# A change to a kernel

A Trainium2 kernel in raw Bass. Each change is traced through the code before it is run; then its result is given, and at the end why.

## The inputs

From the reference program:

~~~python
kernel_name = 'mk_xattn_ffn_d1_seqx_r4_076a68'
~~~

The reference program's inputs, by name, type and shape:

~~~text
x: float32 [4, 512, 1024]
ctx_4096: float32 [4, 64, 1024]
L0_xattn_Wq: float32 [1536, 1024]
L0_xattn_Wk: float32 [384, 1024]
L0_xattn_Wv: float32 [384, 1024]
L0_xattn_Wo: float32 [1024, 1536]
L0_ffn_gate_w: float32 [1024, 8]
L0_ffn_up_w: float32 [1024, 2048]
L0_ffn_down_w: float32 [2048, 1024]
L0_ffn_fc1_w: float32 [1024, 512]
L0_ffn_fc2_w: float32 [512, 1024]
L0_ffn_expert_w: float32 [512, 512]
L0_ffn_ln_gamma: float32 [1024]
L0_ffn_ln_beta: float32 [1024]
~~~

## The kernel

This version passes the check below. Parts that the changes do not touch are left out, as marked.

~~~python
import concourse.bass as bass
from concourse import mybir
from contextlib import ExitStack
def xattn_ffn_kernel(nc, x, ctx, wqkv, wo, gate_w, up_w, down_w, fc1_w, fc2_w, expert_w, gamma, beta, out):
    f32 = mybir.dt.float32
    f32r = mybir.dt.float32r
    ALU = mybir.AluOpType
    ACT = mybir.ActivationFunctionType
    AX = mybir.AxisListType
    P = 128
    B, S, D = x.shape
    C = ctx.shape[2] // B
# ... lines 13 to 19 left out
    F = up_w.shape[0] * P
# ... lines 21 to 25 left out
    ST = S // P
    NT = T // P + 1
    QC, KC = E // P, KVE // P
    FC, LC = F // P, L // P
    NB = S
# ... lines 31 to 44 left out
    with es:
        SLOT = 2 * D
        MM = es.enter_context(nc.sbuf_tensor("operands", [P, 22 * SLOT + 1024], f32r))
        SF = es.enter_context(nc.sbuf_tensor("staging", [P, 6656], f32))
        ident = es.enter_context(nc.sbuf_tensor("ident", [P, P], f32))
        sm = es.enter_context(nc.sbuf_tensor("small", [P, 344], f32))
        PS = es.enter_context(nc.psum_tensor("psum", [P, 8, NB], f32))
# ... lines 52 to 74 left out
        def sem(name, credit=0):
            s = es.enter_context(nc.semaphore(name))
            credits[name] = (s, credit)
            return s
        def past(s, v):
            return s, v + credits[s.name][1]
        idle = es.enter_context(nc.semaphore("idle"))
        def parts3(e, o, lh, ll, rh, rl, first, last):
            e.matmul(o, lh, rh, start=first, stop=False)
            e.matmul(o, lh, rl, start=False, stop=False)
            return e.matmul(o, ll, rh, start=False, stop=last)
        ph_start = sem("constants_ready")
        LN_CHAIN = 18
        rt_ps, nt_ps = PS[:, 7, 0:ST], PS[:, 7, 8:8 + ST]
        nmean = sm[:, 340:344]
        def norm_z(tag, xn, last_free, first=(6, 7), tiles=False):
            def banks(b):
                return first if isinstance(b, int) and b == 0 else (6, 7)
            def z_bank(b, k):
                return PS[:, banks(b)[k % len(banks(b))], :]
# ... lines 95 to 157 left out
            def act_scale(e, t):
                e.wait_ge(*past(ch, LN_CHAIN))
                e.wait_ge(*past(cx, (t + 1) // 2))
                e.activation(xn[:, t, :], xn[:, t, :], ACT.Copy, scale=rstd[:, t:t + 1]).then_inc(zn, 1)
# ... lines 162 to 164 left out
            def pe_t(e, b, k):
# ... lines 166 to 168 left out
                for t in range(ST):
                    m = e.transpose(z_bank(b, k)[:, t * P:(t + 1) * P], xn[:, t, k * P:(k + 1) * P], ident[:])
                m.then_inc(zt, 1)
            def act_hi(e, b, k):
# ... lines 173 to 177 left out
                e.activation(zhi[:, k, :], z_bank(b, k), ACT.Copy).then_inc(zh, 1)
# ... lines 179 to 182 left out
        def mm_groups(e, b, groups, lo_sem, wait_bank, slot_of, done, slot_ready=None, after_group=None, free=None, pe_t=None):
            for g, chunks in enumerate(groups):
# ... lines 185 to 188 left out
                for k in range(DK):
                    if g == 0:
                        e.wait_ge(*past(lo_sem, b * DK + k + 1))
                    for c, ch in enumerate(chunks):
# ... lines 193 to 198 left out
                        m = parts3(e, PS[:, 3 * (g % 2) + c, :], wh, wl, zhi[:, k, :], zlo[:, k, :], k == 0, k == DK - 1)
# ... lines 200 to 254 left out
        def raw_high(e, n):
            e.wait_ge(*past(r_ld[ring(n)], 16 * ring_use(n) + 16))
            e.activation(raw_parts(n)[0], raw_half(n), ACT.Copy).then_inc(w_hia, 1)
# ... lines 258 to 261 left out
        def c_bank(n):
            return PS[:, n, 0:BC] if n < KC else PS[:, n, 0:KVE]
# ... lines 264 to 298 left out
        def p0_pe(e):
            for c in range(KC):
                for k in range(DK):
# ... lines 302 to 307 left out
                    m = parts3(e, c_bank(c), wh, wl, ch, cl, k == 0, k == DK - 1)
# ... lines 309 to 313 left out
            for hf in range(2):
                for t in range(2):
                    for k in range(hf * DK // 2, (hf + 1) * DK // 2):
# ... lines 317 to 321 left out
                        m = parts3(e, c_bank(KC + t), ch, cl, v_w[0][:, k], v_w[1][:, k], k == 0, k == DK - 1)
                        if k == DK - 1:
                            m.then_inc(c_mm, 1)
        def p0_act(e):
            def staged_hi(n):
                e.wait_ge(*past(c_mm, n + 1))
                e.activation(c_stage[n][0], c_bank(n), ACT.Copy).then_inc(c_sh, 1)
# ... lines 329 to 331 left out
            e.activation(sm[:, 336:337], ident[:, 0:1], ACT.Sqrt)
# ... lines 333 to 397 left out
        def a_pe(e):
            def body(b, last):
# ... lines 400 to 411 left out
                for t in range(ST):
# ... lines 413 to 418 left out
                    for k in range(DK):
                        zt_ = [z[:, k, t * P:(t + 1) * P] for z in (zhi, zlo)]
                        m = parts3(e, PS[:, 3 * ((g + 1) % 2) + c, 0:KVE], zt_[0], zt_[1],
# ... lines 422 to 436 left out
        def a_bank(n):
            if n < NQK:
                return PS[:, 3 * (n // 3 % 2) + n % 3, :]
            t = n - NQK
            return PS[:, 3 * ((t // 2 + 1) % 2) + t % 2, 0:KVE]
# ... lines 442 to 445 left out
        def a_hi_out(e, b, n):
# ... lines 447 to 450 left out
            e.activation(stage[r][0][:, 0:w], a_bank(n), ACT.Copy, scale=a_scale(n)).then_inc(a_sh, 1)
# ... lines 452 to 469 left out
        def a_act(e):
            def body(b, last):
                for n in range(A_EV):
# ... lines 473 to 476 left out
                            a_hi(e, b + 1, k)
                    a_hi_out(e, b, n)
                    if n == A_EV - 3 and last:
                        e.wait_ge(*past(ph_start, 2))
                        e.activation(sm[:, 336:337], ident[:, 0:1], ACT.Exp)
                if not last:
                    a_hi(e, b + 1, DK - 1)
            with e.Fori(0, B - 1) as b:
                body(b, False)
            body(B - 1, True)
        def a_dve(e):
            def body(b, last):
                for n in range(A_EV):
                    if n == 9 and not last:
                        a_norm(e, b + 1)
                    if n == A_EV - 1 and not last:
                        for k in range(DK - 1):
                            a_lo(e, b + 1, k)
                    a_lo_out(e, b, n)
                    if last and NQK <= n < A_EV - 1:
                        b_dve_first(e, n - NQK + 1)
                if not last:
                    a_lo(e, b + 1, DK - 1)
            with e.Fori(0, B - 1) as b:
                body(b, False)
            body(B - 1, True)
        def a_stored(e, b, n):
            for r in range(RS):
                e.wait_ge(*past(a_st[r], 32 * (b * a_uses(A_EV)[r] + a_uses(n)[r])))
        NG = B * KV
        NH = NG * G
        KT = NT * P
        VW = P
        QB, KB, PB, VB = 0, 4 * SLOT, Z0, Z0 + 2 * NT * S
        WO0 = 6
        qp = [[mmf(QB + (2 * p + i) * G * S, G * S, HD + 1) for i in range(2)] for p in range(2)]
        kp = [[mmf(KB + (2 * p + i) * KT, KT, HD + 1) for i in range(2)] for p in range(2)]
        vp = [[mmf(VB + (2 * p + i) * NT * VW, NT * VW).rearrange("p (j d) -> p j d", j=NT) for i in range(2)] for p in range(2)]
        pt = [[mmf(PB + (2 * j + i) * S, S) for i in range(2)] for j in range(NT)]
        assert QB + 4 * G * S <= KB and KB + 4 * KT <= WO0 * SLOT and VB + 4 * NT * VW + 2 * P <= 22 * SLOT
        pst = [SF[:, r * S:(r + 1) * S] for r in range(3)]
        ou = [SF[:, (3 + r) * S:(4 + r) * S] for r in range(7)] + [SF[:, 12 * S:13 * S]]
        rb = [raw(mmf(GWO + r * S, S, HD)) for r in range(2)]
        s4 = [sm[:, 296 + ST * r:296 + ST * (r + 1)] for r in range(2)]
        r4 = [sm[:, 304 + ST * r:304 + ST * (r + 1)] for r in range(2)]
        wo_raw = SF[:, 5 * D:6 * D]
        rowst = [mmf(VB + 4 * NT * VW + r * P, P, ST) for r in range(2)]
        nm = [sm[:, 80 + ST * r:80 + ST * (r + 1)] for r in range(2)]
        TH = T // 2
        su, su_first = (PS[:, k:k + 2, :].rearrange("p b n -> p (b n)")[:, NB - TH:NB + TH] for k in (0, 6))
        s_bank = [PS[:, k, :] for k in (3, 4, 5, 7)]
        b_qk = [[sem(f"b_qk_{n}_loaded{p}") for n in ("hi", "lo")] for p in range(2)]
        b_vl = [sem(f"b_v_loaded{p}") for p in range(2)]
        b_cst = sem("b_constants")
        b_S, b_mx = sem("b_max_scores"), sem("b_max", 1)
        b_rt, b_rw = sem("b_row_transposed", 2), sem("b_row_copied", 1)
        b_row = [sem(f"b_row_placed{r}", 16) for r in range(2)]
        b_st, b_ex = sem("b_scores"), sem("b_exp", 3)
        b_lw, b_ad = sem("b_fifth_tile_low_copied"), sem("b_fifth_tile_added")
# ... lines 536 to 542 stand in the diff
        b_os = [sem(f"b_o_stored{r}", 16) for r in range(2 * G)]
        wo_ld, wo_hi, wo_lo = sem("wo_loaded"), sem("wo_hi"), sem("wo_lo", 1)
        NI = NG // 2
        NWO = QC // 2
        def head(i, o):
# ... lines 548 to 553 stand in the diff
            return (i, o - k) if o >= k else (i - 1, o - k + 2 * G)
        def place(o):
            return (o // G) % 2, o % G
        def b_load_q(e, g, p, i):
            e.dma_start(raw(qp[p][i][0:HD, :]).rearrange("p (h s) -> p h s", h=G),
                        q_d[i][bass.ds(g * (G * HD), G * HD), :].rearrange("(h p) s -> p h s", p=HD)).then_inc(b_qk[p][i], 16)
        def b_load_k(e, g, p, i):
            w = T if i else KT
            e.dma_start(raw(kp[p][i][0:HD, 0:w]), k_d[i][bass.ds(g * HD, HD), 0:w]).then_inc(b_qk[p][i], 16)
        def b_load_v(e, g, p):
            for i in range(2):
                e.dma_start(raw(vp[p][i][:, 0:ST, 0:HD]),
                            v_d[i][bass.ds(g * T, S), :].rearrange("(j p) d -> p j d", p=P)).then_inc(b_vl[p], 16)
        def b_load_vc(e, g, p):
            for i, to in ((0, vp[p][0][0:C]), (0, vp[p][0][C:P]), (1, vp[p][1][0:C])):
                e.dma_start(raw(to[:, ST, 0:HD]), v_d[i][bass.ds(g * T + S, C), :]).then_inc(b_vl[p], 16)
        def b_sp_eng(e):
            def row_in(i, o):
                p, a = place(o)
                r = o % 2
                e.wait_ge(*past(b_rw, head(i, o) + 1))
                e.sem_inc(idle, 1)
                e.dma_start(raw(qp[p][0][HD:HD + 1, a * S:(a + 1) * S]).rearrange("o (u s) -> o u s", u=ST),
                            raw(rowst[r])).then_inc(b_row[r], 16)
            def turn(i, o):
                r = o % 2
                e.wait_ge(*past(b_oe, head(i, o) + 1))
                e.sem_inc(idle, 1)
                e.dma_start(s4[r], ou[o][HD:HD + 1, :].rearrange("o (p c) -> o p c", c=ST)).then_inc(b_s4[r], 16)
            def put_recip(i, o):
                r = o % 2
                e.wait_ge(*past(b_rcp, head(i, o) + 1))
                e.sem_inc(idle, 1)
                e.dma_start(sum_row(i, o).rearrange("(p c) -> p c", c=ST), r4[r]).then_inc(b_rs[r], 16)
            def spread(i, o):
                r = o % 2
                e.wait_ge(*past(b_rs[r], 16 * nth(i, o, 2) + 16))
                e.sem_inc(idle, 1)
                e.wait_ge(*past(b_om, head(i, o) - 1))
                e.sem_inc(idle, 1)
                e.dma_start(rb[r], sum_row(i, o).partition_broadcast(HD)).then_inc(b_bc[r], 16)
            def store(i, o):
                e.wait_ge(*past(b_om, head(i, o) + 1))
                e.sem_inc(idle, 1)
                e.dma_start(o_d[bass.ds(head(i, o) * HD, HD), :], ou[o][0:HD, :]).then_inc(b_os[o], 16)
            def body(i, last, first=False):
                for hh in range(2 * G):
                    if not (last and hh + 2 >= 2 * G):
                        row_in(i, hh + 2)
                    if not (first and hh < 1):
                        turn(*before(i, hh, 1))
                    if not (first and hh < 3):
                        spread(*before(i, hh, 3))
                    if not (first and hh < 5):
                        store(*before(i, hh, 5))
                    p, a = place(hh)
                    g = i * 2 + p
                    if a == 0 and not (first and p == 0) and not (last and p == 1):
                        e.wait_ge(*past(b_st, g * (G * NT)))
# ... lines 613 to 618 left out
                    if not (first and hh < 2):
                        put_recip(*before(i, hh, 2))
                    if a == 2 and not (last and p == 1):
                        e.wait_ge(*past(b_pt, g * (G * NT)))
# ... lines 623 to 667 left out
        def b_pool(e):
            def lo(i, o, j):
                k = {0: 1, 2: 2, 4: 3}[j]
                e.wait_ge(*past(b_hia, head(i, o) * 3 + k))
                if j < ST:
                    e.tensor_tensor(pt[j][1], pst[j // 2], raw(pt[j][0]), ALU.subtract).then_inc(b_lop, 1)
                else:
                    e.tensor_tensor(pt[j][0][C:P], pst[j // 2][0:C], raw(pt[j][0][0:C]), ALU.subtract).then_inc(b_lop, 1)
            def scale(i, o):
                r = o % 2
                e.wait_ge(*past(b_bc[r], 16 * nth(i, o, 2) + 16))
                e.wait_ge(*past(b_oe, head(i, o) + 1))
                e.tensor_tensor(ou[o][0:HD, :], ou[o][0:HD, :], rb[r], ALU.mult).then_inc(b_om, 1)
# ... lines 681 to 684 left out
            def body(i, last, with_wo, first=False):
                for hh in range(2 * G):
                    if first and hh < 3:
                        e.wait_ge(*past(b_lop, hh * 3 + 2))
                    elif first and hh < 5:
                        e.wait_ge(*past(wo_lo, hh - 2))
                    else:
                        e.wait_ge(*past(b_om, head(i, hh) - 4))
                    lo(i, hh, 4)
                    e.wait_ge(*past(b_lop, head(i, hh) * 3 + 3))
                    if not (last and hh + 1 >= 2 * G):
                        lo(i, hh + 1, 0)
                        lo(i, hh + 1, 2)
                    if with_wo and hh % G >= 2:
                        wo_low(i, hh // G, hh % G - 2)
                    if last and hh == G + 1:
                        c_units_lo(e, 0, (0, 1))
                    if last and hh == 2 * G - 1:
                        c_units_lo(e, 0, (2, 3))
                    if not (first and hh < 4):
                        scale(*before(i, hh, 4))
            e.wait_ge(*past(a_acc, (B - 1) * A_EV + 9))
            for p in range(2):
                fill(e, p * 5, kp[p][0][HD:HD + 1, 0:T], 1.0)
                fill(e, p * 5 + 1, kp[p][0][HD:HD + 1, T:KT], 0.0)
                fill(e, p * 5 + 2, kp[p][1][HD:HD + 1, :], 0.0)
                fill(e, p * 5 + 3, kp[p][1][0:HD, T:KT], 0.0)
                fill(e, p * 5 + 4, qp[p][1][HD:HD + 1, :], 0.0)
            e.wait_ge(*past(a_acc, B * A_EV))
            for p in range(2):
                fill(e, 10 + p * 6, vp[p][0][:, 0:ST, HD:VW], 1.0)
                fill(e, 11 + p * 6, vp[p][0][0:C, ST, HD:VW], 1.0)
                fill(e, 12 + p * 6, vp[p][0][C:P, ST, HD:VW], 1.0)
                fill(e, 13 + p * 6, vp[p][1][:, 0:ST, HD:VW], 0.0)
                fill(e, 14 + p * 6, vp[p][1][0:C, ST, HD:VW], 0.0)
                fill(e, 15 + p * 6, vp[p][1][C:P, ST, :], 0.0)
            e.wait_ge(*past(b_cst, N_CST))
            lo(0, 0, 0)
            lo(0, 0, 2)
            body(0, False, True, True)
            with e.Fori(1, NWO) as i:
                body(i, False, True)
            with e.Fori(NWO, NI - 1) as i:
                body(i, False, False)
            body(NI - 1, True, False)
            for o in range(2 * G - 4, 2 * G - 1):
                scale(NI - 1, o)
            c_units_lo(e, 1, (0, 1))
            scale(NI - 1, 2 * G - 1)
        N_CST = 22
        def wo_part(i, q, off):
            if isinstance(i, int):
                return mmf((WO0 + 2 * i + q) * SLOT + off, NB)
            return MM[:, bass.ds(i * (2 * SLOT) + ((WO0 + q) * SLOT + off), NB)]
        def b_pe_max(e, i, o, u, bank=su):
            p, a = place(o)
            if a == 0 and u == 0:
                e.wait_ge(*past(b_qk[p][0], 32 * nth(i, o, 2 * G) + 32))
            e.wait_ge(*past(b_mx, head(i, o) * ST + u))
            for h in range(2):
                m = e.matmul(bank[:, h * TH:(h + 1) * TH], qp[p][0][0:HD, a * S + u * P:a * S + (u + 1) * P],
                             kp[p][0][0:HD, h * TH:(h + 1) * TH], start=True, stop=True)
            m.then_inc(b_S, 1)
# ... lines 748 to 754 stand in the diff
            if t > 1 and k == ST:
                b_pe_row(e, 0, t - 2)
        def b_pe(e):
            def st(i, o, j):
                p, a = place(o)
                if j == 0:
                    e.wait_ge(*past(b_row[o % 2], 16 * nth(i, o, 2) + 16))
                    if a == 0:
                        e.wait_ge(*past(b_qk[p][1], 32 * nth(i, o, 2 * G) + 32))
                m = head(i, o)
                if j == 0 or j == 2:
                    e.wait_ge(*past(b_lod, m * 2 + j // 2 - 1))
                else:
                    e.wait_ge(*past(b_ex, m * NT + {1: -2, 3: 0, 4: 1}[j]))
                kh, kl = (t[:, j * P:(j + 1) * P] for t in kp[p])
                qh, ql = (t[:, a * S:(a + 1) * S] for t in qp[p])
                bank = s_bank[(o * NT + j) % 4]
                if j < ST:
                    parts3(e, bank, kh, kl, qh, ql, True, True).then_inc(b_st, 1)
                else:
                    e.matmul(bank, kh, qh, start=True, stop=False)
                    e.matmul(bank, kl, ql, start=False, stop=True).then_inc(b_st, 1)
# ... lines 777 to 783 stand in the diff
                    e.wait_ge(*past(b_lod, head(i, o) * 2 + (j + 1) // 2))
                else:
# ... lines 786 to 795 stand in the diff
                        if not (last and hh + 1 >= 2 * G):
                            st(i, hh + 1, j)
                        if not (last and hh + 3 >= 2 * G):
                            if j < ST:
                                b_pe_max(e, i, hh + 3, j)
                            else:
                                b_pe_row(e, i, hh + 3)
                        if last and hh == 2 * G - 1 and j == 0:
                            e.wait_ge(*past(b_mx, NH * ST))
                            e.wait_ge(*past(wo_lo, 2 * QC))
                            c_step(e, 0, 0, 0)
                        pv(i, hh, j)
            e.wait_ge(*past(a_ev, B * A_EV - 2))
            e.wait_ge(*past(b_cst, 10))
            b_pe_row(e, 0, 2)
            for j in range(NT):
# ... lines 812 to 817 stand in the diff
        def b_act(e):
            def exp(i, o, j):
                m = head(i, o)
                if j < ST:
                    e.wait_ge(*past(b_st, m * NT + j + 1))
                else:
                    e.wait_ge(*past(b_ad, m + 1))
                bank = s_bank[(o * NT + j) % 4]
                if j % 2:
                    e.activation(bank, bank, ACT.Exp).then_inc(b_ex, 1)
                else:
                    e.wait_ge(*past(b_lop, m * 3 + j // 2 - 2))
                    n = P if j < ST else C
                    e.activation(pst[j // 2][0:n], bank[0:n], ACT.Exp).then_inc(b_ex, 1)
            def hi(i, o, j):
                t = head(i, o) * NT + j
                e.wait_ge(*past(b_ex, t + 1))
                e.wait_ge(*past(b_pt, t + 1 - NT))
                n = P if j < ST else C
                e.activation(pt[j][0][0:n], pst[j // 2][0:n], ACT.Copy).then_inc(b_hia, 1)
            def lower(i, o):
                m = head(i, o)
                e.wait_ge(*past(b_st, m * NT + NT))
                e.wait_ge(*past(b_lop, m * 3))
                e.activation(pst[2][0:C], s_bank[(o * NT + ST) % 4][C:P], ACT.Copy).then_inc(b_lw, 1)
            def tiles(i, o, loads=None):
                hi(i, o, 0)
                exp(i, o, 2)
                if loads:
                    loads()
                exp(i, o, 3)
                hi(i, o, 2)
                lower(i, o)
# ... lines 851 to 857 stand in the diff
                e.dma_start(wo_raw, wo[bass.ds(c * P, P), :]).then_inc(wo_ld, 16)
            def wo_high(i, q, h):
                e.wait_ge(*past(wo_ld, (i * 2 + q) * 16 + 16))
                e.activation(wo_part(i, q, h * NB), wo_raw[:, h * NB:(h + 1) * NB], ACT.Copy).then_inc(wo_hi, 1)
            def body(i, last, with_wo, first=False):
                for hh in range(2 * G):
                    p, a = place(hh)
                    g = i * 2 + hh // G
                    if not (last and hh + 1 >= 2 * G):
                        exp(i, hh + 1, 0)
                        exp(i, hh + 1, 1)
                    hi(i, hh, 4)
                    def loads():
                        if a == 0 and not (first and p == 0) and not (last and p == 1):
                            b_load_q(e, g + 1, 1 - p, 1)
                        if a == 1 and not (last and p == 1):
                            e.wait_ge(*past(b_pt, g * (G * NT)))
                            b_load_v(e, g + 1, 1 - p)
                        if with_wo and a == 1:
                            load_wo(i, p)
                        if a == G - 1 and not last:
                            e.wait_ge(*past(b_st, g * (G * NT) + G * NT))
                            b_load_q(e, g + 2, p, 0)
                    if not (last and hh + 1 >= 2 * G):
                        tiles(i, hh + 1, loads)
                    out(i, hh)
                    if not (last and hh + 1 >= 2 * G):
                        exp(i, hh + 1, 4)
                    if with_wo and a >= 2:
                        wo_high(i, p, a - 2)
                    if last and hh == G + 1:
                        c_units_hi(e, 0)
            e.wait_ge(*past(a_acc, B * A_EV))
            exp(0, 0, 0)
            exp(0, 0, 1)
            tiles(0, 0)
            exp(0, 0, 4)
            a_stored(e, B, 0)
            body(0, False, True, True)
            with e.Fori(1, NWO) as i:
                body(i, False, True)
            with e.Fori(NWO, NI - 1) as i:
                body(i, False, False)
            body(NI - 1, True, False)
        def b_dve_max(e, i, o, u, bank=su):
            if u == 0:
                e.wait_ge(*past(b_rt, head(i, o) - 1))
            e.wait_ge(*past(b_S, head(i, o) * ST + u + 1))
            e.tensor_reduce(nm[o % 2][:, u:u + 1], bank[:, 0:T], AX.X, ALU.max, negate=True).then_inc(b_mx, 1)
# ... lines 907 to 913 stand in the diff
                    b_dve_row(e, 0, t - 2)
                b_dve_max(e, 0, t - 1, u, su_first)
        def b_dve(e):
            def split(i, o, j):
                t = head(i, o) * NT + j
                k = head(i, o) * 2 + (j + 1) // 2
                e.wait_ge(*past(b_ex, t + 1))
                e.wait_ge(*past(b_pt, t + 1 - NT))
                bank = s_bank[(o * NT + j) % 4]
                e.tensor_copy(pt[j][0], bank).then_inc(b_hid, 1)
                e.wait_ge(*past(b_hid, k))
                e.tensor_tensor(pt[j][1], bank, raw(pt[j][0]), ALU.subtract).then_inc(b_lod, 1)
            def add(i, o):
                bank = s_bank[(o * NT + ST) % 4]
                e.wait_ge(*past(b_lw, head(i, o) + 1))
                e.tensor_tensor(bank[0:C], bank[0:C], pst[2][0:C], ALU.add).then_inc(b_ad, 1)
            def recip(i, o):
                r = o % 2
                e.wait_ge(*past(b_s4[r], 16 * nth(i, o, 2) + 16))
                e.reciprocal(r4[r], s4[r]).then_inc(b_rcp, 1)
            def body(i, last, first=False):
                for hh in range(2 * G):
                    to_max = not (last and hh + 3 >= 2 * G)
                    to_split = not (last and hh + 1 >= 2 * G)
                    if to_max:
                        b_dve_max(e, i, hh + 3, 0)
                        b_dve_max(e, i, hh + 3, 1)
                    if to_split:
                        split(i, hh + 1, 1)
                    if to_max:
                        b_dve_max(e, i, hh + 3, 2)
                        b_dve_max(e, i, hh + 3, 3)
                    if not (first and hh < 2):
                        recip(*before(i, hh, 2))
                    if to_split:
                        split(i, hh + 1, 3)
                    if to_max:
                        b_dve_row(e, i, hh + 3)
                    if to_split:
                        add(i, hh + 1)
            e.wait_ge(*past(a_acc, B * A_EV))
            split(0, 0, 1)
            split(0, 0, 3)
            b_dve_row(e, 0, 2)
            add(0, 0)
            body(0, False, True)
            with e.Fori(1, NI - 1) as i:
                body(i, False)
            body(NI - 1, True)
            recip(NI - 1, 2 * G - 2)
            recip(NI - 1, 2 * G - 1)
        halves = [SF[:, h * NB:(h + 1) * NB] for h in range(2)]
        j_ld = [sem(f"job_raw{h}") for h in range(2)]
        j_hi, j_lo = sem("job_hi"), sem("job_lo", 2)
        def job_src(j, h):
            kind, c = j
            if kind == "e":
                w, c = (down_w, c) if c < FC else (w_d, c - FC)
                return w[c * P:(c + 1) * P, h * NB:(h + 1) * NB]
            return (up_w if kind == "u" else fc1_w)[c, :, h * NB:(h + 1) * NB]
        def work_slot(c):
            return (c + 2) % FC if c < FC else c
        def job_slot(j):
            if j[0] == "f":
                return FC + j[1] % 2
            return work_slot(j[1])
        def job_load(e, j, m):
            for h in range(2):
                src = job_src(j, h)
                e.wait_ge(*past(j_lo, m * 2 + h - 1))
                e.sem_inc(idle, 1)
                e.dma_start(halves[h], src).then_inc(j_ld[h], 16)
        def job_part(j, h, part):
            return part(job_slot(j))[:, h * NB:(h + 1) * NB]
        def job_hi(e, j, m, free=None):
            if free:
                free()
            for h in range(2):
                e.wait_ge(*past(j_ld[h], m * 16 + 16))
                e.activation(job_part(j, h, slot_hi), halves[h], ACT.Copy).then_inc(j_hi, 1)
        def job_lo(e, j, m, done):
            for h in range(2):
                e.wait_ge(*past(j_hi, m * 2 + h + 1))
                e.tensor_tensor(job_part(j, h, slot_lo), halves[h], raw(job_part(j, h, slot_hi)), ALU.subtract).then_inc(j_lo, 1)
            e.wait_ge(*past(j_lo, m * 2 + 2))
            e.sem_inc(done, 1)
        D_GROUPS = [[("u", 0), ("u", 1), ("u", 2)], [("u", 3), ("u", 4), ("u", 5)], [("f", 0), ("u", 6), ("u", 7)],
                    [("f", 1), ("u", 8), ("u", 9)], [("f", 2), ("u", 10), ("u", 11)], [("u", 12), ("u", 13)],
                    [("f", 3), ("u", 14), ("u", 15)]]
        JOBS_C = {0: [("u", 0)], 1: [("u", 1), ("u", 2)], 2: [("u", 3)]}
        JOBS_FIRST = {-1: [("u", 4), ("u", 5)] + D_GROUPS[2], 0: D_GROUPS[3], 1: [("u", 10), ("u", 11)], 2: [("f", 2), ("u", 12), ("u", 13)],
                      3: D_GROUPS[6], 6: [("f", 0)]}
        JOBS_MID = {-1: [("f", 1)], 2: [("f", 2)], 3: [("f", 3)], 4: [("f", 0)]}
        JOBS_LAST = {-1: [("f", 1)], 0: [("e", 0), ("e", 1), ("e", 2)], 1: [("e", 3), ("e", 4), ("e", 5)],
                     2: [("f", 2), ("e", 6), ("e", 7)], 3: [("f", 3), ("e", 8), ("e", 9)], 4: [("e", 10), ("e", 11)],
                     5: [("e", 12), ("e", 13)]}
        JOBS_E = [("e", c) for c in (FC, 14, 15, *range(FC + 1, FC + LC))]
        E_ORDER = list(range(14)) + [c for _, c in JOBS_E]
        def flat(jobs):
            return [(at, j) for at in sorted(jobs) for j in jobs[at]]
        N_C = len(flat(JOBS_C))
        N_FIRST = len(flat(JOBS_FIRST))
        N_MID = len(flat(JOBS_MID))
        N_LAST = len(flat(JOBS_LAST))
        M_FIRST = N_C
# ... lines 1019 to 1058 left out
        def f_bank(i):
            b0 = 4 + 2 * (i % 2)
            return PS[:, b0:b0 + 2, :].rearrange("p b n -> p (b n)")
        def f_product(e, i):
# ... lines 1063 to 1066 left out
            for lt in range(LC):
                o = f_bank(i)[:, lt * FQ:(lt + 1) * FQ]
                for mt in range(LC):
                    lw = [t[:, mt * L + lt * P:mt * L + (lt + 1) * P] for t in exT]
                    rv = [t[:, mt * FQ:(mt + 1) * FQ] for t in f2[i % 2]]
                    m = parts3(e, o, lw[0], lw[1], rv[0], rv[1], mt == 0, mt == LC - 1)
            m.then_inc(f_mm, 1)
        def f_expert_hi(e):
            e.wait_ge(*past(f_xld, 16))
            e.activation(exT[0], ex_raw, ACT.Copy).then_inc(f_xhi, 1)
        def f_fc2_hi(e, i):
# ... lines 1078 to 1080 left out
            e.activation(f2[i % 2][0], f2_raw[i % 2], ACT.Copy).then_inc(f_hi, 1)
        def f_evac(e, i):
            e.wait_ge(*past(f_mm, i + 1))
            e.wait_ge(*past(f_st, i * 16))
            e.activation(f_out, f_bank(i), ACT.Copy).then_inc(f_ev, 1)
# ... lines 1086 to 1097 left out
        def c_first_loads(e):
            e.wait_ge(*past(b_st, (NH - G) * NT))
# ... lines 1100 to 1145 left out
        def c_units_hi(e, n, units=range(4)):
            for u in units:
                e.wait_ge(*past(cc_ld[u], n * 16 + 16))
                e.activation(cu[u][0], raw(cu[u][1]), ACT.Copy).then_inc(cc_hi, 1)
# ... lines 1150 to 1154 left out
            def tiles(b, jobs=None):
                m = 0
                for t in range(ST):
                    n = b * ST + t
                    if b == FB and t == 0:
                        f_expert_hi(e)
                    if n:
                        c_units_hi(e, n, (0, 1))
                    for j in (jobs or {}).get(t - 1, []):
                        job_hi(e, j, m)
                        m += 1
                    if n:
                        c_units_hi(e, n, (2, 3))
                    if b == FB:
                        f_fc2_hi(e, t)
                        if t:
                            f_evac(e, t - 1)
                    if b == FB + 1 and t == 0:
                        f_evac(e, NQ - 1)
                    if jobs and t == 0:
                        e.wait_ge(*past(cc_st, ST * 16))
                        d_load(e, x1_d, 0)
                    if jobs and t == 1:
                        d_sqrt(e, 0)
            for b in range(B - 1):
                tiles(b)
            tiles(B - 1, JOBS_C)
            for k in range(DK):
                d_hi(e, 0, k)
        def c_pool(e):
            def tiles(b, jobs=None):
                m = 0
                for t in range(ST):
                    n = b * ST + t
                    if n > 1:
                        c_units_lo(e, n, (0, 1))
                    for j in (jobs or {}).get(t - 1, []):
                        job_lo(e, j, m, DONE[j[0]])
                        m += 1
                    if n:
                        c_units_lo(e, n, (2, 3))
            for b in range(B - 1):
                tiles(b)
            tiles(B - 1, JOBS_C)
        def c_bank0(n):
            return 4 if n == B * ST - 1 else 2 * (n % 2)
        def c_step(e, n, t, k):
            u, c = k // CU, k % CU
            if c == 0:
                e.wait_ge(*past(cc_lo, n * 4 + u + 1))
            wh, wl = slot_hi(WO0 + k), slot_lo(WO0 + k)
            for h in range(2):
                hs = slice(h * NB, (h + 1) * NB)
                m = parts3(e, PS[:, c_bank0(n) + h, :], cu[u][0][:, c, :], cu[u][1][:, c, :],
                           wh[:, hs], wl[:, hs], k == 0, k == QC - 1)
            if c == CU - 1:
                m.then_inc(cc_use, 1)
        def c_pe(e):
# ... lines 1213 to 1218 stand in the diff
                            d_pet0(e, 0, q)
                    c_step(e, b * ST + t, t, k)
            for b in range(B - 1):
                for t in range(ST):
                    tile(b, t)
                    if b == FB:
                        f_product(e, t)
            for t in range(ST):
                tile(B - 1, t, t == ST - 1)
            d_pet0(e, 0, DK - 1)
        def c_dve(e):
            def tile(b, t):
                n = b * ST + t
                e.wait_ge(*past(cc_use, n * 4 + 4))
                e.wait_ge(*past(cc_xl, n * 16 + 16))
                e.tensor_tensor(XR, PS[:, c_bank0(n):c_bank0(n) + 2, :].rearrange("p b n -> p (b n)"), XR, ALU.add).then_inc(cc_x1, 1)
            for b in range(B - 1):
                for t in range(ST):
                    if b == FB:
                        if t == 0:
                            f_expert_lo(e)
                        f_fc2_lo(e, t)
                    tile(b, t)
            for t in range(ST - 1):
                tile(B - 1, t)
                if t == 0:
                    d_norm(e, 0)
            for k in range(DK):
                if k == DK - 2:
                    tile(B - 1, ST - 1)
                d_lo(e, 0, k)
        st2 = [SF[:, 5 * D + c * NB:5 * D + (c + 1) * NB] for c in range(3)]
        D_ALL = [c for g in D_GROUPS for c in g]
        D_CUM = [sum(len(x) for x in D_GROUPS[:g + 1]) for g in range(len(D_GROUPS))]
        ND = len(D_ALL)
        assert ND == FC + LC == 20 and FC == 16 and LC == 4
        d_ev, d_sq = sem("d_staged", 3), sem("d_squared")
        d_st = [sem(f"d_stored{c}", 16) for c in range(3)]
        D_USES = [sum(len(x) > c for x in D_GROUPS) for c in range(3)]
        d_gm, d_gc = sem("d_gate_product"), sem("d_gate_chain", 1)
        d_gw = sem("d_gate_weights")
        d_gl, d_gt = sem("d_gate_staged"), sem("d_gate_transposed")
        gTs = sm[:, 216:216 + P]
        gT = [gTs[32 * t:32 * t + 2 * NE, :] for t in range(ST)]
        GC = 7
        def jobs_of(b):
            if isinstance(b, int):
                return (JOBS_FIRST, M_FIRST) if b == 0 else (JOBS_LAST, M_LAST)
            return JOBS_MID, b * N_MID + (M_MID - N_MID)
        def d_sp_eng(e):
            for b in (0, None, B - 1):
                def run(b, n_before):
                    for m, (at, j) in enumerate(flat(jobs_of(b)[0])):
                        job_load(e, j, n_before + m)
                if b is not None:
                    run(b, jobs_of(b)[1])
                else:
                    with e.Fori(1, B - 1) as r:
# ... lines 1277 to 1287 left out
        def d_pe(e):
# ... lines 1289 to 1292 left out
            def body(b, last):
# ... lines 1294 to 1305 left out
                def gate(g):
                    if g == 0:
                        e.wait_ge(*past(d_gw, 18))
                        for k in range(DK):
                            e.matmul(PS[0:2 * NE, 6, :], GW[:, k, :], zhi[:, k, :], start=k == 0, stop=False)
                            m = e.matmul(PS[0:2 * NE, 6, :], GW[:, k, :], zlo[:, k, :], start=False, stop=k == DK - 1)
                        m.then_inc(d_gm, 1)
                    if g == 1:
                        e.wait_ge(*past(d_gl, b + 1))
                        e.sem_inc(idle, 1)
                        e.transpose(PS[:, 6, 0:P], gTs, ident[:]).then_inc(d_gt, 1)
# ... lines 1317 to 1321 left out
        def d_act(e):
            def body(b, last):
                jobs, m0 = jobs_of(b)
                m = [0]
                def run(at, b):
                    for j in jobs.get(at, []):
# ... lines 1328 to 1331 left out
                        elif j[0] == "f" and not (isinstance(b, int) and b == 0 and at <= 0):
# ... lines 1333 to 1340 left out
                for g, chunks in enumerate(D_GROUPS):
# ... lines 1342 to 1347 left out
                    for c, ch in enumerate(chunks):
                        e.wait_ge(*past(d_acc, b * ND + n + c + 1))
                        e.wait_ge(*past(d_st[c], b * (16 * D_USES[c]) + 16 * sum(len(x) > c for x in D_GROUPS[:g])))
                        e.activation(st2[c], PS[:, 3 * (g % 2) + c, :], ACT.Relu if ch[0] == "u" else ACT.Copy).then_inc(d_ev, 1)
                    if g == len(D_GROUPS) - 1 and not last:
                        d_hi(e, b + 1, DK - 1)
                    for c, ch in enumerate(chunks):
# ... lines 1355 to 1360 left out
                        row = ch[1] * P if up else F + ch[1] * P
                        e.dma_start(h_d[bass.ds(b * (F + L) + row, P), :], st2[c]).then_inc(d_st[c], 16)
# ... lines 1363 to 1372 left out
        def d_dve(e):
            def body(b, last):
                n = 0
                for g, chunks in enumerate(D_GROUPS):
# ... lines 1377 to 1386 left out
                    if g == 0:
                        e.wait_ge(*past(d_gm, b + 1))
                        e.sem_inc(idle, 1)
                        for t in range(ST):
                            m = e.tensor_copy(gT[t], PS[0:2 * NE, 6, t * P:(t + 1) * P])
                        m.then_inc(d_gl, 1)
                    if g == 1:
# ... lines 1394 to 1401 left out
                        link(e.tensor_copy(gsum, PS[:, 6, 0:P].rearrange("p (t e) -> p t e", t=ST)[:, :, 0:2 * NE]))
# ... lines 1403 to 1454 left out
        def e_job_hi(e, k):
            for h in range(2):
                q = 2 * k + h
                e.wait_ge(*past(e_jl[q % 6], 16 * (q // 6) + 16))
                e.activation(job_part(JOBS_E[k], h, slot_hi), e_raw[q % 6], ACT.Copy).then_inc(j_hi, 1)
# ... lines 1460 to 1504 left out
        def e_unit_hi(e, n, u):
            e.wait_ge(*past(e_ld[u], n * 16 + 16))
            e.activation(eu[u][0], raw(eu[u][1]), ACT.Copy).then_inc(e_hi, 1)
        def e_pool(e):
            def split(n, u):
                e.wait_ge(*past(e_hi, n * 4 + u + 1))
                e.tensor_tensor(eu[u][1], raw(eu[u][1]), raw(eu[u][0]), ALU.subtract).then_inc(e_lo, 1)
            for u in range(4):
                split(0, u)
            for t in range(1, ST):
                for u in range(4):
                    split(t, u)
            with e.Fori(1, B) as b:
                for t in range(ST):
                    for u in range(4):
                        split(b * ST + t, u)
# ... lines 1521 to 1523 left out
        def e_pe(e):
            def step(t, k, h):
# ... lines 1526 to 1528 left out
                return parts3(e, PS[:, e_bank(t, k, h), :], eu[u][0][:, c, :], eu[u][1][:, c, :],
# ... lines 1530 to 1564 left out
        def bank2(i):
            return PS[:, i:i + 2, :].rearrange("p b n -> p (b n)")
        def e_act(e):
            def step(b, t, first=0):
                n, r = b * ST + t, t % 2
                for u in range(first, 3):
# ... lines 1571 to 1573 left out
                e.activation(yb[r], bank2(e_bank(t, FC, 0)), ACT.Copy, scale=rw[:, bass.ds(n, 1)]).then_inc(e_y, 1)
# ... lines 1575 to 1601 left out
            e.activation(yb[r], bank2(e_bank(ST - 1, FC, 0)), ACT.Copy, scale=rw[:, n:n + 1]).then_inc(e_y, 1)
# ... lines 1603 to 1610 left out
        def e_dve(e):
            def tile(b, t, final=False):
# ... lines 1613 to 1627 left out
                if final:
                    for h in range(2):
                        e.wait_ge(*past(e_half, h + 2))
                        e.tensor_tensor(half(h), PS[:, e_bank(t, 0, h), :], half(h), ALU.add).then_inc(e_add, 1)
# ... lines 1632 to 1674 left out
        def _(e):
# ... lines 1676 to 1678 left out
            e.memset(ident[:], 0.0).then_inc(ph_start, 1)
            e.wait_ge(*past(ph_start, 1))
            e.affine_select(out=ident[:], in_=ident[:], compare_op=ALU.not_equal, fill=1.0, base=0,
# ... lines 1682 to 1746 left out
~~~

## The check

Each version is built for the chip and then run in the instruction-level simulator with its race detector on. The run must end, and the outputs must be finite and agree with the reference within bounds. A version can fail by a data race, a semaphore race, a deadlock, NaN or inf, wrong values, a read of memory that it has not written, or a refusal by the build. The simulator fills memory that was never written with NaN and refuses most reads of bytes that still belong to an earlier tile. The race detector takes semaphore waits and drains, with what follows from them, as order. Queue order serves between TensorE's matmuls and transposes, except in the row-tile case below; on another engine it does not order a compute instruction's write after an earlier compute instruction's read, whatever the distance. It also counts as data races, when nothing orders them, two engines on one PSUM bank and 32-partition quadrant, reads included; two matmuls from different row tiles of one tiling mode into one bank and quadrant; and two Pool instructions in which different Q7 cores both read or both write the same 16 partitions, the cores being counted from each operand's start partition. A wait on an engine's compute instruction covers its earlier compute instructions. Most reads of SBUF or PSUM bytes last written under another tensor's name are refused, padding included.

## Change 1, to the kernel above

~~~diff
--- before.py
+++ after.py
@@ -536,7 +536,7 @@
         b_hia, b_hid = sem("b_hi_by_act"), sem("b_hi_by_dve")
         b_lod, b_lop = sem("b_lo_by_dve", 2), sem("b_lo_by_pool", 3)
         b_pt = sem("b_pv_tile", NT)
-        b_oe, b_rcp, b_om = sem("b_o_left", 1), sem("b_recip"), sem("b_o_scaled", 2)
+        b_oe, b_rcp, b_om = sem("b_o_left", 2), sem("b_recip"), sem("b_o_scaled", 2)
         b_s4 = [sem(f"b_sums_turned{r}") for r in range(2)]
         b_rs = [sem(f"b_recip_stored{r}") for r in range(2)]
         b_bc = [sem(f"b_recip_spread{r}") for r in range(2)]
@@ -548,6 +548,12 @@
             return i * (2 * G) + o
         def nth(i, o, d):
             return i * (2 * G // d) + o // d
+        def o_bank(o):
+            return PS[:, 6 if o % 2 else 2, :]
+        def row_bank(i, o):
+            if isinstance(i, int) and i == 0 and o < 3:
+                return PS[0:ST, 2, 0:P]
+            return PS[0:ST, 0, 0:P]
         def sum_row(i, o):
             return r_d[bass.ds(head(i, o) * S, S)]
         def before(i, o, k):
@@ -748,7 +754,7 @@
         def b_pe_row(e, i, o):
             e.wait_ge(*past(b_mx, head(i, o) * ST + ST))
             e.wait_ge(*past(b_rw, head(i, o)))
-            e.transpose(PS[0:ST, 2, 0:P], nm[o % 2], ident[:]).then_inc(b_rt, 1)
+            e.transpose(row_bank(i, o), nm[o % 2], ident[:]).then_inc(b_rt, 1)
         def b_pe_first(e, t, k):
             if t and k % 2:
                 b_pe_max(e, 0, t - 1, k // 2, su_first)
@@ -777,7 +783,7 @@
             def pv(i, o, j):
                 p, a = place(o)
                 if j == 0:
-                    e.wait_ge(*past(b_oe, head(i, o)))
+                    e.wait_ge(*past(b_oe, head(i, o) - 1))
                     if a == 0:
                         e.wait_ge(*past(b_vl[p], 80 * nth(i, o, 2 * G) + 80))
                 if j % 2:
@@ -786,10 +792,10 @@
                     e.wait_ge(*past(b_lop, head(i, o) * 3 + j // 2 + 1))
                 v0, v1 = (t[:, j, :] for t in vp[p])
                 if j < ST:
-                    parts3(e, PS[:, 6, :], v0, v1, pt[j][0], pt[j][1], j == 0, False).then_inc(b_pt, 1)
+                    parts3(e, o_bank(o), v0, v1, pt[j][0], pt[j][1], j == 0, False).then_inc(b_pt, 1)
                 else:
-                    e.matmul(PS[:, 6, :], v0, pt[j][0], start=False, stop=False)
-                    e.matmul(PS[:, 6, :], v1, pt[j][0], start=False, stop=True).then_inc(b_pt, 1)
+                    e.matmul(o_bank(o), v0, pt[j][0], start=False, stop=False)
+                    e.matmul(o_bank(o), v1, pt[j][0], start=False, stop=True).then_inc(b_pt, 1)
             def body(i, last):
                 for hh in range(2 * G):
                     for j in range(NT):
@@ -812,6 +818,7 @@
                 st(0, 0, j)
             e.wait_ge(*past(a_ev, B * A_EV))
             e.wait_ge(*past(b_cst, N_CST))
+            e.wait_ge(*past(b_rw, 3))
             with e.Fori(0, NI - 1) as i:
                 body(i, False)
             body(NI - 1, True)
@@ -851,7 +858,7 @@
             def out(i, o):
                 e.wait_ge(*past(b_pt, head(i, o) * NT + NT))
                 e.wait_ge(*past(b_os[o], 16 * nth(i, o, 2 * G)))
-                e.activation(ou[o], PS[:, 6, :], ACT.Copy).then_inc(b_oe, 1)
+                e.activation(ou[o], o_bank(o), ACT.Copy).then_inc(b_oe, 1)
             def load_wo(i, q):
                 c = i * 2 + q
                 e.wait_ge(*past(wo_lo, c * 2))
@@ -907,7 +914,7 @@
         def b_dve_row(e, i, o):
             e.wait_ge(*past(b_rt, head(i, o) + 1))
             e.wait_ge(*past(b_row[o % 2], 16 * nth(i, o, 2)))
-            e.tensor_copy(rowst[o % 2], PS[0:ST, 2, 0:P]).then_inc(b_rw, 1)
+            e.tensor_copy(rowst[o % 2], row_bank(i, o)).then_inc(b_rw, 1)
         def b_dve_first(e, t):
             for u in range(ST if t else 0):
                 if t > 1 and u == 2:
@@ -1213,6 +1220,8 @@
             at = {0: [0, 1], 4: [2], 5: [3], 8: [4], 9: [5], 11: [6]}
             def tile(b, t, transposes=False):
                 e.wait_ge(*past(cc_x1, b * ST + t - 1))
+                if b * ST + t == 1:
+                    e.wait_ge(*past(b_oe, NH))
                 for k in range(0 if b or t else 1, QC):
                     if transposes:
                         for q in at.get(k, []):
~~~

### Trace

1. The hunks, in order.
- Hunk 1: the `b_oe` credit goes from 1 to 2.
- Hunk 2: new helpers. `o_bank(o)` is bank 6 for odd `o` and bank 2 for even. `row_bank(i, o)` is bank 2 for literal `i == 0, o < 3`, otherwise `PS[0:ST, 0, 0:P]`, bank 0.
- Hunk 3: `b_pe_row` transposes into `row_bank`.
- Hunk 4: `pv` at j 0 waits for `b_oe` at head - 1 instead of head.
- Hunk 5: the `pv` products go to `o_bank(o)`.
- Hunk 6: PE waits for `b_rw` 3 before the loop.
- Hunk 7: `out` reads `o_bank(o)`.
- Hunk 8: `b_dve_row` reads `row_bank`.
- Hunk 9: tile 1 of phase C on PE waits for `b_oe` NH.

2. Credit. `past(s, v)` adds the credit to v. Three of the declared credits fit one rule. `b_lod` has lowest v = -1 and credit 2, `b_ex` has -2 and 3, `b_pt` has -4 and 5. Each lifts the smallest wait to 1, and if the credit is granted at the start, `past(s, v)` means v real increments. The new smallest for `b_oe` is head 0 - 1 = -1, and credit 2 gives 1. The code that grants credits is left out, but the value fits the same rule. `turn` and `scale` still ask for head + 1 real ones. This closes.

3. Output accumulators with two banks. `pv(i, o, 0)` waits for `b_oe` >= head - 1, so `out` of head - 2 has finished. Head 0 uses bank 2, head 1 bank 6, head 2 bank 2. Head 2 waits for one `b_oe`, which is `out(0,0)` reading bank 2. Since 2*G is 8 (`ou` has eight entries), parity carries over between trips of i. Head 8 has o = 0, bank 2, and needs 7 outs, which cover head 6 in bank 2. ACT reads after `b_pt` head*5 + 5. The alternation closes.

4. Does bank 2 still hold a row when head 0's `pv` starts? Rows 0, 1 and 2 go to bank 2, from `b_pe_first`, `b_dve_first` and the calls with o = 2. DVE copies them and increments `b_rw`. The new `e.wait_ge(*past(b_rw, 3))` precedes `pv(0, 0, 0)`, so all three copies are done. The phase A evacuations of bank 2 are covered by the `a_ev` B*A_EV wait. Bank 6 also served `su_first` for heads 0 to 2. `b_pe_max(0, 3, 0)` waits for `b_mx` 12 before any `pv`, so its readers are done too. This closes.

5. Do PE and DVE agree on `row_bank`? The PE body runs in `Fori(0, NI - 1)` with a register i, so `isinstance` fails and bank 0 is chosen. DVE peels trip 0 with i = 0 but calls with o = hh + 3 >= 3, which also gives bank 0. They agree.

6. Bank 0 is also half of the running-max scores. `su` is banks 0 and 1 flattened, columns NB - TH to NB + TH. T is above 512, since it is S = 512 plus the C context columns, and T = 2*TH. `su` therefore takes the upper TH columns of bank 0 and the lower TH of bank 1. With NT = T//P + 1 = 5, T is below 640, so TH is below 320 and `su` starts above column 192 of bank 0. The row takes columns 0 to 127, so the bytes are disjoint. The Trainium skill's PSUM page, however, makes the unit of conflict a bank and a 32-partition quadrant: a TensorE write beside a VectorE read there collides even at disjoint columns. The max product writes all 128 partitions, quadrant 0 included, and the row copy reads partitions 0 to 3. The order between them must come from semaphores.

7. First direction, row transpose against the preceding max reads. `b_pe_row` waits for `b_mx` head*ST + ST, all four reductions of that head. It also waits for `b_rw` head, the previous row copy. This closes.

8. Second direction: does the next max product wait for the row copy? PE in trip hh runs, for each j, `st(hh+1, j)`, then `b_pe_max(hh+3, j)` or `b_pe_row(hh+3)`, then `pv(hh, j)`. With hh = 0 and then 1, the tail is:
- `b_pe_row(0, 3)`, transposing into bank 0, `b_rt` becomes 4;
- `pv(0, 0, 4)`, waiting for `b_lop` 3;
- `st(0, 2, 0)`, waiting for `b_row[0]` 32 and `b_lod` 3;
- `b_pe_max(0, 4, 0)`, waiting for `b_qk[1][0]` 32 (o = 4 is p 1, a 0) and `b_mx` 16, then writing bank 0.

DVE in trip 0 runs max(3,0), max(3,1), split(1,1), max(3,2), max(3,3), no recip, split(1,3), `b_dve_row(0, 3)`, add(1), then in trip 1 max(4,0). The copy of row 3 reads bank 0 and increments `b_rw` to 4.

9. Each PE wait is tested for cover of that copy.
- `b_mx` 16 is incremented by max(3,3), which precedes split(1,3) and the row copy.
- `b_lod` 3 is split(1,1): heads 0 and 1 give four increments, and the third is head 1's j = 1. It is earlier still on DVE.
- `b_row[0]` 32 is the placement of row 2, which follows `b_rw` 3, not 4.
- `b_lop` 3 is Pool's lo(0,4), after ACT's hi(0,4). ACT issues that before its exp(1,3), on which split(1,3) depends. Nothing on that chain follows DVE's row copy of head 3.
- `b_qk` is a load of q and k. Its SP or ACT issue waits do not involve `b_rw` 4 in the printed lines. For p = 1 the first load's issue is in left-out lines, but the next head removes this question.

10. Correction for that one unseen load: take hh = 1 to hh = 2. PE issues `b_pe_row(0, 4)`, `pv(0, 1, 4)`, `st(0, 3, 0)`, `b_pe_max(0, 5, 0)`. Here o = 5 has a = 1, so no `b_qk` wait exists. The waits are `b_lop` 6, `b_row[1]` 32 (row 3), `b_lod` 5 (split(2,1)) and `b_mx` 20 (max(4,3)). Row copy 4 sets `b_rw` 5, after split(2,3) on DVE. None of these waits reaches it. The first PE wait that does is in `b_pe_row(0, 5)`, `past(b_rw, 5)`, four max products later. A middle trip has the same shape for all heads.

11. Did the old code need this order? It used bank 2 for rows, apart from `su` in banks 0 and 1, so the missing wait on `b_rw` was harmless there. `pv` wrote only bank 6. Moving the row to bank 0 creates the pair.

12. Remaining places. At the last trip `c_step(0, 0, 0)` writes banks 0 and 1 after `b_mx` NH*ST. The last row, head NH-1, is transposed at hh = 4, and `st(7, 0)` waits for its placement through `b_row`, which follows its copy. Ordered. Phase C tile 1 writes banks 2 and 3, and the new `b_oe` NH wait covers the last read of bank 2. Both close.

13. Weighing. The output double buffering holds. The certain fault is DVE's `tensor_copy(rowst[o % 2], row_bank(i, o))` in bank 0, quadrant 0, against PE's next `b_pe_max(..., 0)` in the same bank and quadrant, with no semaphore path between them. It recurs from the first loop trips. The bytes do not overlap, so values could survive in the simulator, but the race check counts the bank. No wait cycle was found: the new waits ask for increments made without PE's later work. The forecast is a data race by PSUM bank conflict.

Verdict before the run: it fails with a data race (chance of passing: 4 in 100).

### Result

The version failed with a data race.

~~~text
PsumBankConflict: PSUM bank conflict (core 0): DVE READ(psum) and the earlier PE WRITE(psum) both use PSUM bank 0, partitions 0-31, and nothing orders them: the earlier instruction is PE instruction #2154 and engine DVE is only synchronized with PE instructions through #2148.
Prior Instruction I-10200 :  PE Matmult wait:S[b_max]>=R[PE_tmp_10197] out=[dt.float32@psum_set+224:[[4096, 128], [1, 288]]] in=[dt.float32r@operands_set+9472:[[46080, 96], [1, 288]], dt.float32r@operands_set+4096:[[46080, 96], [1, 128]]] start_tensor_calc=True stop_tensor_calc=True tile_size=(128, 128) tile_position=(0, 0) 
Current Instruction I-6970 : DVE TensorCopy wait:S[b_row_placed1]>=32 out=[dt.float32r@operands_set+44672:[[46080, 4], [1, 128]]] in=[dt.float32@psum_set:[[4096, 4], [1, 128]]]  update:S[b_row_copied]++1
~~~

## Trying a fix

Steps 8 and 13 found it: I-6970, waiting for b_row_placed1 32, copies row 3; I-10200 is a max product at column 224 of bank 0, consistent with head 4. A repair must make each product into `su` wait for the preceding row's copy.

~~~diff
--- before.py
+++ after.py
@@ -748,4 +748,6 @@
                 e.wait_ge(*past(b_qk[p][0], 32 * nth(i, o, 2 * G) + 32))
             e.wait_ge(*past(b_mx, head(i, o) * ST + u))
+            if u == 0 and bank is su:
+                e.wait_ge(*past(b_rw, head(i, o)))
             for h in range(2):
                 m = e.matmul(bank[:, h * TH:(h + 1) * TH], qp[p][0][0:HD, a * S + u * P:a * S + (u + 1) * P],
~~~

Before head n's first product, n row copies are then done, which covers row n-1; later products follow in queue order. The `su_first` calls stay exempt, since head 2's first product precedes row 1's transpose and would deadlock. In the loop, the copy needs only earlier PE work, such as `split(1, 3)` after `st(0, 1, 3)`, so no cycle appears. The remaining risk is a fault in bank 2 or phase C's left-out lines that this race hid. Chance of passing: 87 in 100.

The patched version passed the check.

The passed check confirms that the `b_rw` wait orders the reported pair; nothing was run on a chip. It cures the fault; a head's first `su` product, and the PE work queued behind it, no longer overlaps the preceding row's copy. The first try's "must make each product into `su` wait" is too strong: a row bank free of `su` products, suitably ordered, would also serve, and the products after a head's first already wait for that copy through `b_mx`.

## Why change 1 failed

The deciding rule, bank and 32-partition quadrant whatever the columns, is in the check and in the Trainium skill's PSUM page. Before the change, rows stood in bank 2, apart from `su`, so `b_pe_max` needed no wait on `b_rw`.

A chip would be harmed when the two overlap: that page gives `PSUM_COLLISION` and wrong read data (not run).

The trace in hindsight. Steps 6 to 9 decided it, and the failing run bears them out. One statement in step 10 is false: the first PE wait that reaches row copy 4 is not in `b_pe_row(0, 5)`. `b_pe_max(0, 5, 1)` waits for `b_mx` 21, which max(5,0) increments after that copy on DVE, so only the u = 0 product is unordered with the copy. The verdict is not affected, and the patched version's wait at u = 0 fits this.

Step 9 left the first `b_qk[1][0]` load open, because its issue lines are left out; step 10 avoided it with head 5. The result settles that doubt, since the reported matmul is head 4's first and it was not ordered with the copy. The width of 288 also confirms step 6's bound on TH and the start above column 192. Step 2 rested on left-out lines for how credits are granted. No second fault showed in the patched version.

To carry over. When a small PSUM tile moves to another bank, list every access to that bank and quadrant, reads included, and check that semaphores order each one with the small tile's accesses from other engines. A wait for work that the reader's engine does before the read does not order the read, and disjoint columns do not help.
